# A change to a kernel

A Trainium2 kernel in raw Bass. Each change is traced through the code before it is run; then its result is given, and at the end why.

## The inputs

From the reference program:

~~~python
kernel_name = 'mk_gnn_ffn_d1_gnn_r8_481e9d'
~~~

The reference program's inputs, by name, type and shape:

~~~text
x: float32 [12500, 256]
src: int32 [200000]
dst: int32 [200000]
edge_weight: float32 [200000]
L0_gnn_W1: float32 [256, 256]
L0_gnn_b1: float32 [256]
L0_gnn_W2: float32 [256, 256]
L0_gnn_b2: float32 [256]
L0_ffn_W1: float32 [256, 1024]
L0_ffn_b1: float32 [1024]
L0_ffn_Wg: float32 [1024, 8]
L0_ffn_bg: float32 [8]
L0_ffn_Wd: float32 [8, 1024, 256]
L0_ffn_bd: float32 [8, 256]
~~~

## The kernel

This version passes the check below. Parts that the changes do not touch are left out, as marked.

~~~python
import concourse.bass as bass
from concourse import mybir
from contextlib import ExitStack
P = 128
def bass_gnn_then_routed_ffn(
    nc: bass.Bass,
    x: bass.AP,
    src: bass.AP,
    dst: bass.AP,
    edge_weight: bass.AP,
    gnn_W1: bass.AP,
    gnn_b1: bass.AP,
    gnn_W2: bass.AP,
    gnn_b2: bass.AP,
    ffn_W1: bass.AP,
    ffn_b1: bass.AP,
    ffn_Wg: bass.AP,
    ffn_bg: bass.AP,
    ffn_Wd: bass.AP,
    ffn_bd: bass.AP,
    out: bass.AP,
):
    f32, i32, i16 = mybir.dt.float32, mybir.dt.int32, mybir.dt.int16
    ALU, ACT, AX = mybir.AluOpType, mybir.ActivationFunctionType, mybir.AxisListType
    N, C = x.shape
    E = dst.shape[0]
    HID = ffn_W1.shape[1]
    NX = ffn_Wg.shape[1]
    KC = C // P
    KH = HID // P
    T = 4
    GE = T * P
    W = 96
    SLOTS = 8
    HALF = SLOTS // 2
    ITERS = -(-E // (GE * SLOTS))
    NG = ITERS * SLOTS
    NH = NG // HALF
    NB = -(-N // P)
    LAST = N - (NB - 1) * P
    NPAD = NB * P
    LEAD = 3
    DEPTH = 5
    AGG = NPAD + W
    LATE = DEPTH + 1
    NRING = 3
    HA = (NB - LATE) // 2
    CLEAR = AGG * 17 // 32
    GCH = -(-NG // P)
    AHEAD = 4
    TBL = NG + AHEAD * HALF
    FULL_ROWS = E // GE
    LAST_EDGES = E - FULL_ROWS * GE
    FIRST_GATHERS = [max(1, -(-(E - (NG - 1 - u) * GE) // P)) if E < (NG - u) * GE else T for u in range(HALF)]
    FEWER = [T - n for n in FIRST_GATHERS] + [0] * HALF
    BODY = (GCH - 1) * P
    TAILG = NG - BODY
    NT = NB + NX - 1
    QB = 4
    RING = 2 * QB
    LB = 7
    PAY = HID + C
    FAR = float(NT * P)
    PG = P + NX
    PERB = 512 // PG
    FUSED = 2 * PERB
    EPS = 1e-5
    PACK = 14
    KWIN = (N - 1) // W
    LNT = 7
    LNR = LNT * P
    LNC = NB // LNT
    RAWI = LNC // 2 + 1
    LNSHORT = LNC * LNR - N
    assert NH - 1 + LEAD >= NB and LATE + 2 * HA == NB
    assert SLOTS == 2 * HALF and HALF == 4 and NB < 256 and NPAD < (1 << PACK)
    assert NB % (2 * LB) == 0 and C + (KH - FUSED) * P <= 512 and 0 < TAILG <= 32 and FULL_ROWS > BODY
    assert NB == LNC * LNT and LNC == 2 * (RAWI - 1) and RAWI % 2 == 0 and LNC == 14 and NT % RING == 1 and NH < P
    assert ITERS % 2 == 1 and ITERS > RAWI + 2 and RAWI % 4 == 0 and E > (NG - SLOTS) * GE
    xn_d = nc.dram_tensor("xn_scratch", [N, C], f32, kind="Internal").ap()
    h1_d = nc.dram_tensor("h1_scratch", [NPAD, C], f32, kind="Internal").ap()
    gate_d = nc.dram_tensor("gate_scratch", [NB, P], f32, kind="Internal").ap()
    pay_d = nc.dram_tensor("pay_scratch", [NPAD, PAY], f32, kind="Internal").ap()
    ctx = ExitStack()
    with ctx:
        def sb(name, shape, dt=f32):
            return ctx.enter_context(nc.sbuf_tensor(name, shape, dt))
        def ps(name, shape):
            return ctx.enter_context(nc.psum_tensor(name, shape, f32))
        def sem(name):
            return ctx.enter_context(nc.semaphore(name))
        aggT = sb("aggT", [P, KC, AGG])
        rows = sb("rows", [P, SLOTS, T, C])
        tdst = sb("tdst", [P, T, TBL])
# ... lines 95 to 97 left out
        S = sb("S", [P, HALF, T, W])
# ... lines 99 to 102 left out
        wins = sb("wins", [1, NG, 2], i32)
        wg1 = sb("wg1", [P, KC, C])
        wg2 = sb("wg2", [P, KC, C])
        w1 = sb("w1", [P, KC, HID])
        identg = sb("identg", [P, KH, PG])
        b1col = sb("b1col", [P, KH])
        brow = sb("brow", [P, 2 * C + NX])
        zb = sb("zb", [P, C])
# ... lines 111 to 113 left out
        upto = sb("upto", [P, P])
        zeros = sb("zeros", [P, KC, P])
        stage = sb("stage", [P, KC, P])
        zneg = sb("zneg", [P, C])
        zexp = sb("zexp", [P, C])
        work = sb("work", [P, 16 * C])
        HT = work[:, 0:HID].rearrange("p (k n) -> p k n", k=KH)
        hid = work[:, HID:2 * HID].rearrange("p (k n) -> p k n", k=KH)
        payh = work[:, 2 * HID:3 * HID]
        w0 = 3 * HID
        xnT = work[:, w0:w0 + C].rearrange("p (k n) -> p k n", k=KC)
        xn2, x1, xb = (work[:, w0 + C * n:w0 + C * (n + 1)] for n in (1, 2, 3))
        hout = payh[:, 0:C]
# ... lines 127 to 132 left out
        LG = sb("LG", [P, NB + DEPTH + 1, NX])
        lgflat = LG[:, :, :].rearrange("p b e -> p (b e)")
        lg0 = 0
        def of_logits(*shape):
            nonlocal lg0
            n = 1
            for d in shape:
                n *= d
            lg0 += n
            assert lg0 <= (NB + DEPTH + 1) * NX
            return lgflat[:, lg0 - n:lg0]
# ... lines 144 to 159 left out
        RW = GCH * GE
        def table(n, dt=f32):
            v = flat[:, n * RW:(n + 1) * RW]
            return (v if dt is f32 else v.bitcast(dt)).rearrange("p (c e) -> p c e", c=GCH)
        rdst_i, rsrc_i, rwgt, rdst, rsrc, rrel = table(0, i32), table(1, i32), table(2), table(3), table(4), table(5)
        def gvec(n, dt=f32):
            v = flat[:, 6 * RW + n * GCH:6 * RW + (n + 1) * GCH]
            return v if dt is f32 else v.bitcast(dt)
        def grow(n, dt=f32):
            v = work[0:1, n * GCH * P:(n + 1) * GCH * P]
            return v if dt is f32 else v.bitcast(dt)
        rflat = rows[:, :, :, :].rearrange("p s t c -> p (s t c)")
        def gate(n):
            return rflat[:, n * NB * NX:(n + 1) * NB * NX].rearrange("p (b e) -> p b e", e=NX)
        def per_node(n):
            return rflat[:, 7 * NB * NX + n * NB:7 * NB * NX + (n + 1) * NB]
        wdk = flat[:, 0:NX * KH * C].rearrange("p (k xc) -> p k xc", k=KH)
        o1 = NX * KH * C
        bd = flat[:, o1:o1 + NX * C]
        o2 = o1 + NX * C
        obuf = flat[:, o2:o2 + QB * C].rearrange("p (b c) -> p b c", b=QB)
        payx = flat[:, o2 + QB * C:o2 + QB * C + QB * PAY].rearrange("p (b f) -> p b f", b=QB)
        o3 = o2 + QB * C
        lane_is = flat[:, o3:o3 + NRING * LB * P].rearrange("p (s b n) -> p s b n", s=NRING, b=LB)
        o4 = o3 + NRING * LB * P
        in_tile = [work[:, at:at + LB * NT].rearrange("p (b n) -> p b n", b=LB) for at in (0, LB * NT, 3 * HID)]
        tile_is = flat[:, o4:o4 + NRING * LB * NT].rearrange("p (s b n) -> p s b n", s=NRING, b=LB)
        HTx = work[:, 0:2 * HID].rearrange("p (b k n) -> p b k n", b=2, k=KH)
        assert KC == 2 and max(o3 + QB * PAY, o4 + NRING * LB * NT) <= KC * AGG and 6 * RW + 8 * GCH <= KC * AGG
        assert 8 * GCH * P <= 16 * C and 7 * NB * NX + 16 * NB <= SLOTS * T * C
        pA = ps("pA", [P, 2, 512])
        pZ = ps("pZ", [P, 512])
        pT = ps("pT", [P, 512])
        pB = ps("pB", [P, 1024])
        pC = ps("pC", [P, 1024])
        pOV = pZ[:, C:C + KC * W]
        pROW = (pC[0:1, 0:NG], pT[0:1, 0:NG])
        pL = pT[:, 0:NT]
        pG = pZ[0:NB, 0:P]
        pF = pC[:, :].rearrange("p (b n) -> p b n", b=2)[:, :, 0:PERB * PG].rearrange("p b (c g) -> p b c g", g=PG)
        pLG = pZ[:, C + KC * W:C + KC * W + NX]
        def group_sum(u):
            at = u % 2 * C
            return pA[:, u // 2, at:at + KC * W]
        block = ctx.enter_context(nc.Block())
        s_held = {e.engine: sem(f"held_{n}") for n, e in
                  (("sync", nc.sync), ("pool", nc.gpsimd), ("dve", nc.vector), ("act", nc.scalar))}
        s_const = sem("constants_ready")
        NCONST = 10 + sum(n > 0 for n in FEWER)
        s_rows_clear = sem("edge_rows_padded")
        s_rows = [sem(f"edge_rows_loaded_{n}") for n in ("src", "dst", "weight")]
        s_w = sem("weights_loaded")
        s_tchain = sem("dve_table_step")
        s_float = sem("edge_rows_float")
        s_rel = sem("edge_rows_relative")
        s_tT = sem("table_transposed")
        s_tcopied = sem("table_copied")
        s_gvec = sem("group_vectors_ready")
        s_grow = sem("group_rows_ready")
        s_regs = sem("register_table_ready")
        s_tbl_clear = sem("tables_cleared")
        s_st = sem("row_statistics_taken")
        s_var = sem("row_variance_ready")
        s_std = sem("row_std_ready")
        s_rstd = sem("row_rstd_ready")
        s_nmr = sem("row_scales_ready")
        s_na = sem("rows_normalised")
        s_xin = sem("x_chunk_loaded")
        s_xs = sem("x_chunk_statistics_taken")
        s_xvar = sem("x_chunk_variance_ready")
        s_xstd = sem("x_chunk_std_ready")
        s_xrstd = sem("x_chunk_rstd_ready")
        s_xnmr = sem("x_chunk_scales_ready")
# ... lines 233 to 247 left out
        s_zexp = [sem(f"Z_exp_ready_{l}") for l in range(2)]
        s_zb = [sem(f"Z_biased_{l}") for l in range(2)]
        s_zneg = [sem(f"Z_negative_part_{l}") for l in range(2)]
        s_elu = [sem(f"elu_ready_{l}") for l in range(2)]
# ... lines 252 to 264 left out
        s_gelu = sem("hidden_activated")
        s_log = sem("logits_ready")
        s_lgp = sem("logits_parts_ready")
        s_lg = sem("logits_copied")
# ... lines 269 to 299 left out
        def need(eng, semaphore, value):
            if isinstance(value, int) and value < 1:
                return
            eng.wait_ge(semaphore, value)
        def hold(eng, semaphore, value):
            if isinstance(value, int) and value < 1:
                return
            eng.wait_ge(semaphore, value)
            if not isinstance(value, int):
                eng.sem_inc(s_held[eng.engine], 1)
        class Steps:
            def __init__(self, eng, semaphore):
                self.eng, self.sem, self.base, self.n = eng, semaphore, 0, 0
            def then(self, ins, own=False):
                self.n += 1
                ins.then_inc(self.sem, 1)
                (hold if own else need)(self.eng, self.sem, self.base + self.n)
        def within(value, low, high):
            return nc.s_assert_within(value, low, high, skip_runtime_bounds_check_because=
                                      "windows end at the group's largest dst, which is below the number of nodes")
        def runs(eng, count):
            yield 0
            with eng.Fori(1, count - 1) as i:
                yield i
            yield count - 1
        def block_of(j):
            return bass.ds(j * -P + (NB - 1) * P, P)
        def flows(k, j):
            return not isinstance(j, int) or j - k < NB
        def half_flags(eng, layer, h):
            v = eng.value_load(regs[0:1, bass.ds(h, 1), 0 if layer else 3], min_val=0, max_val=(1 << 17) - 1)
            return v >> 16, (v >> 8) & 255, v & 255
        def overflow_windows(eng, g):
            ws = eng.value_load(wins[0:1, bass.ds(g, 1), 0], min_val=0, max_val=NG * P)
            we = eng.value_load(wins[0:1, bass.ds(g, 1), 1], min_val=0, max_val=NG * P)
            return ws, we
        def ticks(eng, start, end, tick):
            with eng.If(start < end):
                with eng.Fori(start, end) as j:
                    tick(nc.s_assert_within(j, 0, NB - 1, skip_runtime_bounds_check_because=
                                            "the table's last end is the number of blocks"))
        @block.sync
        def _(sp):
            tables = ((rsrc_i, src, s_rows[0]), (rdst_i, dst, s_rows[1]), (rwgt, edge_weight, s_rows[2]))
            def body(to, frm, done):
                sp.dma_start(to[:, 0:GCH - 1, :],
                             frm[0:BODY * GE].rearrange("(c p e) -> p c e", p=P, e=GE)).then_inc(done, 16)
            def tail(to, frm, done):
                sp.dma_start(to[0:FULL_ROWS - BODY, GCH - 1, :],
                             frm[BODY * GE:FULL_ROWS * GE].rearrange("(p e) -> p e", e=GE)).then_inc(done, 16)
                sp.dma_start(to[FULL_ROWS - BODY:FULL_ROWS - BODY + 1, GCH - 1, 0:LAST_EDGES],
                             frm[FULL_ROWS * GE:E].rearrange("(a e) -> a e", a=1)).then_inc(done, 16)
# ... lines 352 to 358 left out
            for to, frm in ((wg1, gnn_W1), (wg2, gnn_W2), (w1, ffn_W1),
                            (identg[:, :, P:PG], ffn_Wg)):
                sp.dma_start(to[:, :, :], frm.rearrange("(k p) n -> p k n", p=P)).then_inc(s_w, 16)
            for at, frm in ((0, gnn_b1), (C, gnn_b2), (2 * C, ffn_bg)):
# ... lines 363 to 378 left out
            def load_x(j):
                if isinstance(j, int) and j == 0:
                    sp.dma_start(xb[0:LAST, :], x[(NB - 1) * P:N, :]).then_inc(s_xb, 16)
                else:
                    sp.dma_start(xb, x[block_of(j), :]).then_inc(s_xb, 16)
# ... lines 384 to 398 left out
            for j in range(DEPTH):
                blocks_io(j, lambda: load_x(j), x1_rows=j > 0, hidden_rows=False)
            with sp.Fori(DEPTH, NB) as j:
                blocks_io(j, lambda: load_x(j))
            for j in range(NB, NB + DEPTH):
                blocks_io(j, x1_rows=j == NB)
            sp.wait_ge(s_stage[1], NB + 1)
            for k in range(KH):
                sp.dma_start(wdk[:, k, :].rearrange("p (x c) -> p x c", x=NX),
                             ffn_Wd[:, k * P:(k + 1) * P, :].rearrange("x p c -> p x c")).then_inc(s_wd, 16)
# ... lines 409 to 415 left out
        def _(pool):
# ... lines 417 to 438 left out
            def gathers(layer, source, h, quarter, first=False):
                half = quarter % 2
                for u in range(HALF):
                    s = half * HALF + u
                    if u == 0:
                        hold(pool, s_idx[layer], h + 1)
                    hold(pool, s_mm[layer], HALF * h + u + 1)
                    for t in range(FIRST_GATHERS[u] if first else T):
                        at = idx[:, quarter, u, t:t + 1]
                        pool.indirect_dma_start(rows[:, s, t, :], None, source,
                                                bass.IndirectOffsetOnAxis(at, 0))\
                            .then_inc(s_gath[layer][s], 16)
            def halves(layer, source, low, high):
                for h in range(low, high):
                    gathers(layer, source, h, h % 4)
            def rounds(layer, source, low, high):
                with pool.Fori(low // 4, high // 4) as r:
                    for n in range(4):
                        gathers(layer, source, 4 * r + (low % 4 + n), (low + n) % 4)
            RAWH = 2 * RAWI + 1
            LOOPS = (RAWH - 2) // 4 * 4 + 2
# ... lines 460 to 472 left out
            def gather(t, q, r):
                hold(pool, s_ids, t + 1)
                pool.indirect_dma_start(payx[:, q, :], None, pay_d,
                                        bass.IndirectOffsetOnAxis(ids[:, r:r + 1], 0)).then_inc(s_pg[q], 16)
            def gather_gates(t, q, r):
                pool.indirect_dma_start(gates[:, q:q + 1], None, gate_d.rearrange("b (p a) -> (b p) a", a=1),
                                        bass.IndirectOffsetOnAxis(ids[:, r:r + 1], 0)).then_inc(s_gg[q], 16)
            def scatter(t, q, r):
                hold(pool, s_o, t + 3)
                pool.indirect_dma_start(out, bass.IndirectOffsetOnAxis(ids[:, r:r + 1], 0), obuf[:, q, :],
                                        None, bounds_check=N - 1, oob_is_err=False).then_inc(s_out[q], 16)
# ... lines 484 to 499 left out
        def _(act):
            def copy_table(n):
                c = n % GCH
                cnt = P if c < GCH - 1 else TAILG
                act.wait_ge(s_tT, n + 1)
                at = NG - c * P - cnt
                act.activation((tsrc, twgt, tdst)[n // GCH][:, :, at:at + cnt],
                               pB[:, (n % 2) * 512:(n % 2 + 1) * 512].rearrange("p (t g) -> p t g", t=T)[:, :, 0:cnt],
                               ACT.Copy).then_inc(s_tcopied, 1)
# ... lines 509 to 517 left out
            def stage_block(layer, j, h):
                act.wait_ge(s_add[layer], HALF * h + HALF)
                hold(act, s_z[layer], j + 1)
                act.activation(stage[:, :, :], aggT[:, :, block_of(j)],
                               ACT.Copy).then_inc(s_stage[layer], 1)
            def exponent(layer, j):
                act.wait_ge(s_zb[layer], j + 2)
                act.wait_ge(s_elu[layer], j + 1)
                act.activation(zneg[:, :], zb[:, :], ACT.Relu, scale=-1.0).then_inc(s_zneg[layer], 1)
                act.wait_ge(s_zneg[layer], j + 1)
                act.activation(zexp[:, :], zneg[:, :], ACT.Exp, scale=-1.0).then_inc(s_zexp[layer], 1)
            def tick1(j, h):
                if flows(0, j):
                    stage_block(0, j, h)
                exponent(0, j)
                if flows(0, j):
                    hold(act, s_stage[0], j + 2)
                    act.activation(aggT[:, :, block_of(j)], zeros[:, :, :], ACT.Copy).then_inc(s_blkclear, 1)
            def tick2(j, h):
                if flows(0, j):
                    stage_block(1, j, h)
                if flows(1, j):
                    exponent(1, j)
                if flows(2, j):
                    act.wait_ge(s_var2, j + 1)
                    act.wait_ge(s_xn2, j + 1)
                    act.activation(bstd[:, 0:1], bmv[:, 1:2], ACT.Sqrt, bias=epsc[:, :]).then_inc(s_std2, 1)
                act.wait_ge(s_hback, j + 2)
                act.wait_ge(s_payfree, j + 1)
                act.activation(payh[:, 0:FUSED * P].rearrange("p (b c n) -> p b c n", b=2, n=P), pF[:, :, :, 0:P],
                               ACT.Copy)
                act.activation(payh[:, FUSED * P:], pT[:, C:C + (KH - FUSED) * P], ACT.Copy).then_inc(s_payc, 1)
                if flows(4, j):
                    act.wait_ge(s_hb, j + 2)
                    act.wait_ge(s_log, j + 2)
                    act.activation(HT, hid, ACT.Gelu).then_inc(s_gelu, 1)
            for sm in (s_stage[0], s_zexp[0], s_stage[1], s_zexp[1], s_std2, s_gelu, s_payc):
                act.sem_inc(sm, 1)
            def chunk_rows(c):
                at = c * LNR - ((c + 3) >> 4) * LNSHORT - ((c + 2) >> 4) * LNR
                return bass.ds(at if isinstance(c, int) else nc.s_assert_within(
                    at, 0, N - LNR, skip_runtime_bounds_check_because="the last chunk ends at the last row"), LNR)
            def load_chunk(c, buf):
                act.dma_start(xc[buf], x[chunk_rows(c), :].rearrange("(p t) f -> p t f", t=LNT)).then_inc(s_xin, 16)
            def row_root(pair, s):
                act.wait_ge(s_var, pair + 1)
                act.activation(std[:, s:s + 2, :], mv[:, s:s + 2, :, 1], ACT.Sqrt, bias=epsc[:, :]).then_inc(s_std, 1)
            def row_normalise(pair, s):
                act.wait_ge(s_nmr, pair + 1)
                for n in range(2):
                    for t in range(T):
                        last = act.activation(rows[:, s + n, t, :], rows[:, s + n, t, :], ACT.Identity,
                                              bias=nmr[:, s + n, t:t + 1], scale=rstd[:, s + n, t:t + 1])
                    last.then_inc(s_na, 1)
            def chunk_root(c):
                act.wait_ge(s_xvar, c + 1)
                act.activation(xstd[:, :], xmv[:, :, 1], ACT.Sqrt, bias=epsc[:, :]).then_inc(s_xstd, 1)
            def chunk_normalise(c, buf):
                act.wait_ge(s_xnmr, c + 1)
                for t in range(LNT):
                    last = act.activation(xc[buf][:, t, :], xc[buf][:, t, :], ACT.Identity,
                                          bias=xnmr[:, t:t + 1], scale=xrstd[:, t:t + 1])
                last.then_inc(s_xna, 1)
            def chunk_store(c, buf):
                hold(act, s_xna, c + 1)
                act.dma_start(xn_d[chunk_rows(c), :].rearrange("(p t) f -> p t f", t=LNT), xc[buf])\
                   .then_inc(s_xst, 16)
# ... lines 585 to 613 left out
            for layer in range(2):
                with act.Fori(0 if layer else RAWI, ITERS) as i:
                    for half in range(2):
                        h = 2 * i + half
                        _, start, end = half_flags(act, layer, h)
                        ticks(act, start, end, lambda j: (tick1, tick2)[layer](j, h))
                _, start, end = half_flags(act, layer, NH)
                ticks(act, start, end, lambda j: (tick1, tick2)[layer](j, NH))
                if layer == 0:
                    tick1(NB, None)
            act.wait_ge(s_dlog, 1)
            act.activation(gate(1)[:, LATE:, :], gate(0)[:, LATE:, :], ACT.Exp).then_inc(s_gexp, 1)
            for j in range(NB, NB + DEPTH):
                tick2(j, None)
                if j == NB + DEPTH - 2:
                    act.preload_act_table(ACT.Exp)
            act.wait_ge(s_dlog, 2)
            act.activation(gate(1)[:, 0:LATE, :], gate(0)[:, 0:LATE, :], ACT.Exp).then_inc(s_gexp, 1)
            NUM = per_node(12)
# ... lines 633 to 642 left out
            def copy_half(t, b2):
                act.wait_ge(s_eT, t + 1)
                act.wait_ge(s_y, t + 1)
                act.activation(HTx[:, b2, 0:KH // 2, :],
                               (pB, pC)[b2][:, 0:512].rearrange("p (k n) -> p k n", k=KH // 2),
                               ACT.Copy).then_inc(s_eTa, 1)
            with act.Fori(0, NT // 2) as i:
# ... lines 650 to 653 left out
        def _(dve):
# ... lines 655 to 658 left out
            def stage_idx(layer, h, at):
                to = idx[:, bass.ds(at, 1), :, :].rearrange("p a g t -> p (a g) t")
                v.tensor_copy(to, tsrc[:, :, bass.ds(h * HALF, HALF)].rearrange("p t g -> p g t"))\
                 .then_inc(s_idx[layer], 1)
            def tables():
# ... lines 664 to 670 left out
                LO, HI, D, Q = gvec(0), gvec(1), gvec(2), gvec(3)
# ... lines 672 to 695 left out
            dve.wait_ge(s_const, 4)
            v.tensor_copy(identg[:, :, 0:P], ident[:, :].unsqueeze(1).to_broadcast([P, KH, P])).then_inc(s_const, 1)
            dve.wait_ge(s_const, NCONST)
            dve.wait_ge(s_tcopied, 3 * GCH)
            dve.wait_ge(s_tbl_clear, 3)
            def build_S(layer, g, half):
                dve.wait_ge(s_mm[layer], g + (SLOTS - HALF + 1))
                for t in range(T):
                    last = v.tensor_scalar(S[:, half, t, :], iota_w[:, :], tdst[:, t, bass.ds(g, 1)],
                                           twgt[:, t, bass.ds(g, 1)], ALU.is_equal, ALU.mult)
                last.then_inc(s_S[layer], 1)
            def overflow(layer, g, base):
                ws, we = overflow_windows(dve, g)
                with dve.If(ws < we):
                    with dve.Fori(ws, we) as w:
# ... lines 711 to 720 left out
                        far = aggT[:, :, bass.ds(at, W)]
                        v.tensor_tensor(far, far, pOV.rearrange("p (k n) -> p k n", k=KC), ALU.add)\
                         .then_inc(s_ovadd[layer], 1)
                        hold(dve, s_ovadd[layer], w + 1)
            def bases_of(h, u):
                pair = dve.value_load(regs[0:1, bass.ds(h, 1), 1 + u // 2], min_val=0,
                                      max_val=(1 << 2 * PACK) - 1)
                return [nc.s_assert_within(one, 0, N - 1, skip_runtime_bounds_check_because=
                                           "a dst is below the number of nodes")
                        for one in (pair & ((1 << PACK) - 1), pair >> PACK)]
            def wide_groups(layer, h):
                hold(dve, s_add[layer], HALF * h + HALF)
                for u in range(0, HALF, 2):
                    bases = bases_of(h, u)
                    for n in range(2):
                        overflow(layer, HALF * h + u + n, bases[n])
            def pair_ready(layer, h, u):
                bases = bases_of(h, u)
                dve.wait_ge(s_mm[layer], HALF * h + u + 2 + SLOTS)
                return bases
            def add_group(layer, h, u, base):
                g = HALF * h + u
                hold(dve, s_add[layer], g + HALF)
                to = aggT[:, :, bass.ds(base, W)]
                v.tensor_tensor(to, to, group_sum(u).rearrange("p (k n) -> p k n", k=KC), ALU.add)\
                 .then_inc(s_add[layer], 1)
            def next_matrices(layer, h, u):
                for n in range(2):
                    build_S(layer, HALF * h + HALF + u + n, u + n)
            def row_statistics(pair, s, value):
                for n in range(2):
                    dve.wait_ge(s_gath[0][s + n], value - 16 * FEWER[s + n])
                    for t in range(T):
                        last = v.bn_stats(stats[:, s + n, t, :], rows[:, s + n, t, :])
                last.then_inc(s_st, 1)
                hold(dve, s_st, pair + 1)
                for n in range(2):
                    for t in range(T):
                        last = v.bn_aggr(mv[:, s + n, t, :], stats[:, s + n, t, :])
                last.then_inc(s_var, 1)
            def row_scales(pair, s):
                dve.wait_ge(s_std, pair + 1)
                v.reciprocal(rstd[:, s:s + 2, :], std[:, s:s + 2, :]).then_inc(s_rstd, 1)
                dve.wait_ge(s_rstd, pair + 1)
                v.scalar_tensor_tensor(out=nmr[:, s:s + 2, :], in0=mv[:, s:s + 2, :, 0], scalar=-1.0,
                                       in1=rstd[:, s:s + 2, :], op0=ALU.mult, op1=ALU.mult).then_inc(s_nmr, 1)
            def chunk_statistics(c, buf):
                dve.wait_ge(s_xin, 16 * (c + 1))
                for t in range(LNT):
                    last = v.bn_stats(xstats[:, t, :], xc[buf][:, t, :])
                last.then_inc(s_xs, 1)
                hold(dve, s_xs, c + 1)
                for t in range(LNT):
                    last = v.bn_aggr(xmv[:, t, :], xstats[:, t, :])
                last.then_inc(s_xvar, 1)
            def chunk_scales(c):
                dve.wait_ge(s_xstd, c + 1)
                v.reciprocal(xrstd[:, :], xstd[:, :]).then_inc(s_xrstd, 1)
                dve.wait_ge(s_xrstd, c + 1)
                v.scalar_tensor_tensor(out=xnmr[:, :], in0=xmv[:, :, 0], scalar=-1.0, in1=xrstd[:, :],
                                       op0=ALU.mult, op1=ALU.mult).then_inc(s_xnmr, 1)
            def z_biased(layer, j):
                dve.wait_ge(s_z[layer], j + 1)
                dve.wait_ge(s_zexp[layer], j + 1)
                dve.wait_ge(s_elu[layer], j + 1)
                v.tensor_tensor(zb[:, :], pZ[:, 0:C], brow[:, layer * C:(layer + 1) * C], ALU.add)\
                 .then_inc(s_zb[layer], 1)
            def elu(layer, j, to):
                dve.wait_ge(s_zneg[layer], j + 1)
                v.tensor_scalar(zb[:, :], zb[:, :], 0.0, None, ALU.max).then_inc(s_eln[layer], 1)
                if layer == 0:
                    dve.wait_ge(s_free[0], j + 1)
                dve.wait_ge(s_eln[layer], j + 1)
                dve.wait_ge(s_zexp[layer], j + 2)
                return v.scalar_tensor_tensor(out=to, in0=zexp[:, :], scalar=-1.0, in1=zb[:, :],
                                              op0=ALU.add, op1=ALU.add)
            def tick1(j):
                z_biased(0, j)
                elu(0, j, hout).then_inc(s_elu[0], 1)
            bc = Steps(dve, s_tick)
            def logits_before(j):
                dve.wait_ge(s_payc, j + 1)
                dve.wait_ge(s_log, j + 1)
                v.tensor_reduce(lgpart[:, 0, :], pF[:, :, :, P:PG].rearrange("p b c e -> p e b c"),
                                axis=AX.XY, op=ALU.add)
                v.tensor_tensor(lgpart[:, 1, :], pLG, brow[:, 2 * C:2 * C + NX], ALU.add).then_inc(s_lgp, 1)
                dve.wait_ge(s_lgp, j + 1)
                v.tensor_tensor(LG[:, bass.ds(j * -1 + (NB + DEPTH), 1), :].rearrange("p b e -> p (b e)"), lgpart[:, 0, :],
                                lgpart[:, 1, :], ALU.add).then_inc(s_lg, 1)
            def tick2(j, between=None):
                bc.base, bc.n = 3 * j, 0
                if flows(1, j):
                    z_biased(1, j)
                logits_before(j)
                if between:
                    between()
                if flows(3, j):
                    dve.wait_ge(s_xT, j + 1)
                    dve.wait_ge(s_hT, j + 1)
                    v.tensor_copy(xnT, pT[:, 0:C].rearrange("p (k n) -> p k n", k=KC)).then_inc(s_xTc, 1)
                if flows(4, j):
                    dve.wait_ge(s_hT, j + 1)
                    dve.wait_ge(s_gelu, j + 1)
                    v.tensor_tensor(hid, pB[:, :].rearrange("p (k n) -> p k n", k=KH),
                                    b1col[:, :].unsqueeze(2).to_broadcast([P, KH, P]), ALU.add).then_inc(s_hb, 1)
                if flows(1, j):
                    bc.then(elu(1, j, zb[:, :]))
                if flows(2, j):
                    dve.wait_ge(s_std2, j + 2)
                    bc.then(v.reciprocal(bstd[:, 1:2], bstd[:, 0:1]))
                    dve.wait_ge(s_xT, j + 1)
                    v.tensor_scalar(xn2, x1, bmv[:, 0:1], bstd[:, 1:2], ALU.subtract, ALU.mult).then_inc(s_xn2, 1)
                if flows(1, j):
                    dve.wait_ge(s_xb, 16 * (j + 1))
                    dve.wait_ge(s_free[1], j + 1)
                    dve.wait_ge(s_xn2, j + 2)
                    v.tensor_tensor(x1, zb[:, :], xb, ALU.add).then_inc(s_elu[1], 1)
                    dve.wait_ge(s_elu[1], j + 2)
                    bc.then(v.bn_stats(bstat[:, :], x1), own=True)
                    v.bn_aggr(bmv[:, :], bstat[:, :]).then_inc(s_var2, 1)
            for u in range(HALF):
                build_S(0, u, u)
            row_statistics(0, 0, 16 * T)
            dve.wait_ge(s_grow, 1)
            LOr, HIr, NVf, INC, STA = grow(1, i32), grow(0), grow(2), grow(3), grow(4)
            tc.then(v.tensor_copy(LOr[:, 0:NG], pROW[0]))
# ... lines 847 to 859 left out
            A, B, R = grow(5), grow(6), grow(7, i32)
            FL = grow(2)
            FLX = (grow(1), grow(2))
# ... lines 863 to 885 left out
            for word, ends, to in ((0, A1, 3), (1, A, 0)):
                F = FLX[word]
# ... lines 888 to 891 left out
            tc.then(v.memset(work[:, LNT * C:2 * HID + C], 0.0))
            tc.then(v.memset(pZ[:, :], 0.0))
            tc.then(v.memset(pT[:, 0:C], 0.0))
            v.memset(bmv[:, :], 1.0).then_inc(s_regs, 1)
            for sm in (s_zb[0], s_zb[1], s_xn2, s_hb, s_elu[0], s_elu[1], s_var2, s_xTc, s_lg):
                dve.sem_inc(sm, 1)
            dve.sem_inc(s_o, 2)
            dve.wait_ge(s_regs, 1)
            dve.wait_ge(s_aggclear, 3)
            for layer in range(2):
                if layer:
# ... lines 903 to 907 left out
                    for at in range(AHEAD):
                        stage_idx(layer, at, at)
                    tc.then(v.memset(pC[:, :], 0.0))
                dve.sem_inc(s_add[layer], HALF)
                if layer == 0:
# ... lines 913 to 940 left out
                def add_half(i, half, later):
                    h = 2 * i + half
                    ovf, start, end = half_flags(dve, layer, h)
                    with dve.If(ovf > 0):
                        wide_groups(layer, h)
                    ticks(dve, start, end, (tick1, tick2)[layer])
                    for u in range(0, HALF, 2):
                        bases = pair_ready(layer, h, u)
                        for n in range(2):
                            add_group(layer, h, u + n, bases[n])
                        if later:
                            next_matrices(layer, h, u)
# ... lines 953 to 958 left out
                _, start, end = half_flags(dve, layer, NH)
                ticks(dve, start, end, (tick1, tick2)[layer])
                if layer == 0:
                    tick1(NB)
# ... lines 963 to 966 left out
            EARLY, LAST_ONES, ALL = slice(LATE, NB), slice(0, LATE), slice(0, NB)
            def wide(a, b):
                return a[:, b].unsqueeze(2).to_broadcast([P, b.stop - b.start, NX])
            def across(a, b):
                return a.unsqueeze(1).to_broadcast([P, b.stop - b.start, NX])
            def less_max(b):
                gc.then(v.tensor_reduce(MXg[:, b], LG[:, b, :], axis=AX.X, op=ALU.max))
                v.tensor_tensor(DLg[:, b, :], LG[:, b, :], wide(MXg, b), ALU.subtract).then_inc(s_dlog, 1)
            def largest(b):
                gc.then(v.tensor_reduce(EMg[:, b], EXg[:, b, :], axis=AX.X, op=ALU.max))
                gc.then(v.tensor_tensor(SCg[:, b, :], EXg[:, b, :], wide(EMg, b), ALU.is_equal))
            def preferred(b):
                gc.then(v.tensor_tensor(SCg[:, b, :], SCg[:, b, :], across(prefer[:, :], b), ALU.mult))
                gc.then(v.tensor_reduce(SMXg[:, b], SCg[:, b, :], axis=AX.X, op=ALU.max))
            def one_choice(b):
                gc.then(v.tensor_tensor(SCg[:, b, :], SCg[:, b, :], wide(SMXg, b), ALU.is_equal))
            def valid_choice(b):
                v.tensor_tensor(OHg[:, b, :], SCg[:, b, :], wide(VAL, b), ALU.mult).then_inc(s_oh, 1)
            def gate_sums(b):
                gc.then(v.tensor_reduce(SMg[:, b], EXg[:, b, :], axis=AX.X, op=ALU.add))
                gc.then(v.reciprocal(RSg[:, b], SMg[:, b]))
            def running(experts, b):
                for e in experts:
                    last = v.tensor_tensor_scan(INCg[:, b, e], CNTg[:, b, e], CNTg[:, b, e], 0.0, ALU.add, ALU.bypass)
                gc.then(last)
            def chosen_places(b):
                gc.then(v.tensor_tensor(PLg[:, b, :], PLg[:, b, :], OHg[:, b, :], ALU.mult))
                gc.then(v.tensor_reduce(ATg[:, b], PLg[:, b, :], axis=AX.X, op=ALU.add))
            dve.wait_ge(s_lg, NB + 1)
            dve.wait_ge(s_mm[1], NG + SLOTS)
            less_max(EARLY)
            gc.then(v.tensor_scalar(VAL, node[:, :], float(N), None, ALU.is_lt))
            gc.then(v.tensor_scalar(FARV, VAL, -FAR, FAR, ALU.mult, ALU.add))
            gc.then(v.tensor_scalar(NUM, node[:, :], -float(N), None, ALU.add))
            tick2(NB)
            dve.wait_ge(s_gexp, 1)
            tick2(NB + 1, lambda: largest(EARLY))
            preferred(EARLY)
            tick2(NB + 2, lambda: one_choice(EARLY))
            valid_choice(EARLY)
            tick2(NB + 3, lambda: gate_sums(EARLY))
            tick2(NB + 4)
            dve.wait_ge(s_rank, 1)
            for n in range(2):
                last = v.tensor_copy(CNTg[:, LATE + n * HA:LATE + (n + 1) * HA, :],
                                     pA[:, n, 0:HA * NX].rearrange("p (b e) -> p b e", e=NX))
            last.then_inc(s_cnt, 1)
            dve.wait_ge(s_cnt, 1)
            running(range(0, 5), EARLY)
            logits_before(NB + DEPTH)
            dve.wait_ge(s_lg, NB + DEPTH + 2)
            less_max(LAST_ONES)
            running(range(5, NX), EARLY)
            dve.wait_ge(s_gexp, 2)
            largest(LAST_ONES)
            preferred(LAST_ONES)
            one_choice(LAST_ONES)
            valid_choice(LAST_ONES)
            dve.wait_ge(s_rank, 2)
            for n in range(2):
                b = slice(LATE + n * HA, LATE + (n + 1) * HA)
                last = v.tensor_tensor(PLg[:, b, :], INCg[:, b, :],
                                       pA[:, n, 0:HA * NX].rearrange("p (b e) -> p b e", e=NX), ALU.add)
            gc.then(last)
            chosen_places(EARLY)
            dve.wait_ge(s_rank, 3)
            late_counts, late_ranks = (p[:, 0:LATE * NX].rearrange("p (b e) -> p b e", e=NX) for p in (pC, pB))
            gc.then(v.tensor_copy(CNTg[:, 0:LATE, :], late_counts))
            gc.then(v.tensor_tensor(CNTg[:, 0, :], CNTg[:, 0, :], INCg[:, NB - 1, :], ALU.add))
            running(range(NX), LAST_ONES)
            n_e, tiles, ends, starts, first = (zexp[:, 8 * n:8 * n + NX] for n in range(5))
# ... lines 1038 to 1061 left out
                def blocks(a, width):
                    return a[:, c * LB:c * LB + LB].unsqueeze(2).to_broadcast([P, LB, width])
# ... lines 1064 to 1073 left out
            def stage_ids(t, r):
                v.tensor_copy(ids[:, r:r + 1], lists[:, bass.ds(t, 1)]).then_inc(s_ids, 1)
# ... lines 1076 to 1083 left out
            v.tensor_scalar(etab[0:1, :], ex, float(C), None, ALU.mult).then_inc(s_etr, 1)
            dve.wait_ge(s_wd, 16 * (KH + 1))
            dve.wait_ge(s_etr, 1)
            def copy_half(t, b2):
                dve.wait_ge(s_eT, t + 1)
                v.tensor_copy(HTx[:, b2, KH // 2:KH, :],
                              (pB, pC)[b2][:, 512:1024].rearrange("p (k n) -> p k n", k=KH // 2)).then_inc(s_eTd, 1)
            def output(t, q, nth):
                ec = dve.value_load(etab[0:1, bass.ds(t, 1)], min_val=0, max_val=(NX - 1) * C)
                dve.wait_ge(s_y, t + 3)
                v.tensor_tensor(obuf[:, q, :], pA[:, q % 2, 0:C], bd[:, bass.ds(ec, C)], ALU.add).then_inc(s_yb, 1)
                dve.wait_ge(s_gg[q], 16 * nth)
                dve.wait_ge(s_yb, t + 1)
                v.scalar_tensor_tensor(out=obuf[:, q, :], in0=obuf[:, q, :], scalar=gates[:, q:q + 1],
                                       in1=payx[:, q, HID:PAY], op0=ALU.mult, op1=ALU.add).then_inc(s_o, 1)
# ... lines 1099 to 1110 left out
        def _(pe):
            mm = nc.tensor.matmul
            for layer in range(2):
                pe.sem_inc(s_mm[layer], SLOTS)
            pe.wait_ge(s_const, 4)
            def transposed(n, rowtable, c):
                cnt = P if c < GCH - 1 else TAILG
                need(pe, s_tcopied, n - 1)
                for t in range(T):
                    at = (n % 2) * 512 + t * P
                    last = nc.tensor.transpose(pB[:, at:at + cnt], rowtable[0:cnt, c, t * P:(t + 1) * P],
                                               flip[0:cnt, P - cnt:P])
                last.then_inc(s_tT, 1)
# ... lines 1124 to 1133 left out
            for c in range(GCH):
                cnt = P if c < GCH - 1 else TAILG
                at = NG - c * P - cnt
                for to, vector in zip(pROW, (gvec(0), gvec(3))):
                    last = mm(to[:, at:at + cnt], vector[0:cnt, c:c + 1], flip[0:cnt, P - cnt:P],
                              start=True, stop=True)
            last.then_inc(s_grow, 1)
            pe.wait_ge(s_tcopied, 3 * GCH)
            pe.wait_ge(s_regs, 1)
            pe.wait_ge(s_const, NCONST)
            for sm in (s_xT, s_hT, s_z[0], s_z[1], s_log, s_hback):
                pe.sem_inc(sm, 1)
            pe.sem_inc(s_y, 2)
            def products(slot, Sx, to, semaphore):
                for k in range(KC):
                    for t in range(T):
                        last = mm(to[:, k * W:(k + 1) * W], rows[:, slot, t, k * P:(k + 1) * P], Sx[:, t, :],
                                  start=(t == 0), stop=(t == T - 1))
                last.then_inc(semaphore, 1)
            def z_part(layer, j):
                wg = (wg1, wg2)[layer]
                pe.wait_ge(s_stage[layer], j + 2)
                pe.wait_ge(s_zb[layer], j + 2)
                for k in range(KC):
                    last = mm(pZ[:, 0:C], stage[:, k, :], wg[:, k, :], start=(k == 0), stop=(k == KC - 1))
                last.then_inc(s_z[layer], 1)
            def tick1(j):
                z_part(0, j)
            def tick2(j):
                if flows(4, j - 1):
                    pe.wait_ge(s_gelu, j + 1)
                pe.wait_ge(s_payc, j + 1)
                pe.wait_ge(s_lg, j + 2)
                for m in range(FUSED):
                    mm(pF[:, m // PERB, m % PERB, :], HT[:, m, :], identg[:, m, :], start=True, stop=True)
                if flows(3, j):
                    pe.wait_ge(s_xTc, j + 2)
                for m in range(FUSED, KH):
                    at = C + (m - FUSED) * P
                    last = nc.tensor.transpose(pT[:, at:at + P], HT[:, m, :], ident[:, :])
                last.then_inc(s_hback, 1)
                if flows(1, j):
                    pe.wait_ge(s_zb[1], j + 2)
                for m in range(FUSED, KH):
                    last = mm(pLG, HT[:, m, :], identg[:, m, P:PG], start=(m == FUSED), stop=(m == KH - 1))
                last.then_inc(s_log, 1)
                if flows(3, j):
                    pe.wait_ge(s_hb, j + 2)
                    for m in range(KH):
                        for k in range(KC):
                            last = mm(pB[:, m * P:(m + 1) * P], w1[:, k, m * P:(m + 1) * P], xnT[:, k, :],
                                      start=(k == 0), stop=(k == KC - 1))
                    last.then_inc(s_hT, 1)
                if flows(0, j):
                    z_part(1, j)
                if flows(2, j):
                    pe.wait_ge(s_xn2, j + 2)
                    pe.wait_ge(s_payc, j + 2)
                    for k in range(KC):
                        last = nc.tensor.transpose(pT[:, k * P:(k + 1) * P], xn2[:, k * P:(k + 1) * P], ident[:, :])
                    last.then_inc(s_xT, 1)
            def rows_ready(layer, i, h, u, half, raw):
                if raw:
                    pe.wait_ge(s_na, HALF * h + u + 1)
                else:
                    pe.wait_ge(s_gath[layer][half * HALF + u], (i + 1) * (16 * T) - 16 * FEWER[half * HALF + u])
            def half_of(layer, i, half, raw, tick):
                h = 2 * i + half
                ovf, start, end = half_flags(pe, layer, h)
                with pe.If(ovf > 0):
                    for u in range(HALF):
                        ws, we = overflow_windows(pe, HALF * h + u)
                        with pe.If(ws < we):
                            with pe.Fori(ws, we) as w:
                                rows_ready(layer, i, h, u, half, raw)
                                pe.wait_ge(s_ovS[layer], w + 1)
                                products(half * HALF + u, Sov, pOV, s_ovmm[layer])
                            pe.wait_ge(s_ovadd[layer], we)
# ... lines 1212 to 1224 left out
            pe.wait_ge(s_na, HALF * (2 * RAWI + 1))
            for layer, tick in ((0, tick1), (1, tick2)):
                with pe.Fori(0 if layer else RAWI, ITERS) as i:
                    for half in range(2):
# ... lines 1229 to 1231 left out
            def early(what, n):
                b = slice(LATE + n * HA, LATE + (n + 1) * HA)
                return mm(pA[:, n, 0:HA * NX], what[:, :], gate(3)[:, b, :].rearrange("p b e -> p (b e)"),
                          start=True, stop=True)
            def late(to, what):
                return mm(to[:, 0:LATE * NX], what[:, :], gate(3)[:, 0:LATE, :].rearrange("p b e -> p (b e)"),
                          start=True, stop=True)
            for j in range(NB, NB + DEPTH):
                tick2(j)
                if j == NB + DEPTH - 2:
                    pe.wait_ge(s_oh, 1)
# ... lines 1243 to 1252 left out
            late(pB, upto)
            late(pC, ones).then_inc(s_rank, 1)
            pe.wait_ge(s_xTc, NB + 3)
            for c in range(NB // LB):
# ... lines 1257 to 1259 left out
                for k in range(LB):
                    last = mm(pL, lane_is[:, n, k, :], tile_is[:, n, k, :],
                              start=(c == 0 and k == 0), stop=(c == NB // LB - 1 and k == LB - 1))
                last.then_inc(s_lmm, 1)
            pe.wait_ge(s_gfin, 1)
            nc.tensor.transpose(pG, per_node(4), ident[:, :]).then_inc(s_gT, 1)
            pe.wait_ge(s_wd, 16 * (KH + 1))
            pe.wait_ge(s_etr, 1)
            def transpose_tile(i, q):
                pe.wait_ge(s_pg[q], 16 * (i + 1))
                for m in range(KH):
                    last = nc.tensor.transpose((pB, pC)[q % 2][:, m * P:(m + 1) * P],
                                               payx[:, q, m * P:(m + 1) * P], ident[:, :])
                last.then_inc(s_eT, 1)
            def expert(t, q):
                ec = pe.value_load(etab[0:1, bass.ds(t, 1)], min_val=0, max_val=(NX - 1) * C)
                pe.wait_ge(s_o, t + 1)
                pe.wait_ge(s_eTa, t + 1)
                pe.wait_ge(s_eTd, t + 1)
                for m in range(KH):
                    last = mm(pA[:, q % 2, 0:C], HTx[:, q % 2, m, :], wdk[:, m, bass.ds(ec, C)],
                              start=(m == 0), stop=(m == KH - 1))
                last.then_inc(s_y, 1)
            transpose_tile(0, 0)
# ... lines 1284 to 1288 left out
_INS = ['x', 'src', 'dst', 'edge_weight', 'L0_gnn_W1', 'L0_gnn_b1', 'L0_gnn_W2', 'L0_gnn_b2',
        'L0_ffn_W1', 'L0_ffn_b1', 'L0_ffn_Wg', 'L0_ffn_bg', 'L0_ffn_Wd', 'L0_ffn_bd']
def kernel(**inputs):
# ... lines 1292 to 1297 left out
    for name in _INS:
        a = _np.ascontiguousarray(inputs[name])
        arrays[f"in_{name}_dram"] = a
        args.append(nc.dram_tensor(f"in_{name}_dram", a.shape, _mybir.dt.from_np(a.dtype), kind="ExternalInput").ap())
    args.append(nc.dram_tensor("out_0_dram", inputs['x'].shape, _mybir.dt.float32, kind="ExternalOutput").ap())
# ... lines 1303 to 1307 left out
~~~

## The check

Each version is built for the chip and then run in the instruction-level simulator with its race detector on. The run must end, and the outputs must be finite and agree with the reference within bounds. A version can fail by a data race, a semaphore race, a deadlock, NaN or inf, wrong values, a read of memory that it has not written, or a refusal by the build. The simulator fills memory that was never written with NaN and refuses most reads of bytes that still belong to an earlier tile. The race detector takes semaphore waits and drains, with what follows from them, as order. Queue order serves between TensorE's matmuls and transposes, except in the row-tile case below; on another engine it does not order a compute instruction's write after an earlier compute instruction's read, whatever the distance. It also counts as data races, when nothing orders them, two engines on one PSUM bank and 32-partition quadrant, reads included; two matmuls from different row tiles of one tiling mode into one bank and quadrant; and two Pool instructions in which different Q7 cores both read or both write the same 16 partitions, the cores being counted from each operand's start partition. A wait on an engine's compute instruction covers its earlier compute instructions. Most reads of SBUF or PSUM bytes last written under another tensor's name are refused, padding included.

## Change 1, to the kernel above

~~~diff
--- before.py
+++ after.py
@@ -197,7 +197,7 @@
         pL = pT[:, 0:NT]
         pG = pZ[0:NB, 0:P]
         pF = pC[:, :].rearrange("p (b n) -> p b n", b=2)[:, :, 0:PERB * PG].rearrange("p b (c g) -> p b c g", g=PG)
-        pLG = pZ[:, C + KC * W:C + KC * W + NX]
+        pLG = pC[:, 512 - NX:512]
         def group_sum(u):
             at = u % 2 * C
             return pA[:, u // 2, at:at + KC * W]
@@ -809,9 +809,9 @@
                                 lgpart[:, 1, :], ALU.add).then_inc(s_lg, 1)
             def tick2(j, between=None):
                 bc.base, bc.n = 3 * j, 0
+                logits_before(j)
                 if flows(1, j):
                     z_biased(1, j)
-                logits_before(j)
                 if between:
                     between()
                 if flows(3, j):
@@ -1000,9 +1000,11 @@
             gc.then(v.tensor_scalar(NUM, node[:, :], -float(N), None, ALU.add))
             tick2(NB)
             dve.wait_ge(s_gexp, 1)
-            tick2(NB + 1, lambda: largest(EARLY))
+            tick2(NB + 1)
+            largest(EARLY)
             preferred(EARLY)
-            tick2(NB + 2, lambda: one_choice(EARLY))
+            tick2(NB + 2)
+            one_choice(EARLY)
             valid_choice(EARLY)
             tick2(NB + 3, lambda: gate_sums(EARLY))
             tick2(NB + 4)
@@ -1166,17 +1168,15 @@
                 pe.wait_ge(s_lg, j + 2)
                 for m in range(FUSED):
                     mm(pF[:, m // PERB, m % PERB, :], HT[:, m, :], identg[:, m, :], start=True, stop=True)
+                for m in range(FUSED, KH):
+                    last = mm(pLG, HT[:, m, :], identg[:, m, P:PG], start=(m == FUSED), stop=(m == KH - 1))
+                last.then_inc(s_log, 1)
                 if flows(3, j):
                     pe.wait_ge(s_xTc, j + 2)
                 for m in range(FUSED, KH):
                     at = C + (m - FUSED) * P
                     last = nc.tensor.transpose(pT[:, at:at + P], HT[:, m, :], ident[:, :])
                 last.then_inc(s_hback, 1)
-                if flows(1, j):
-                    pe.wait_ge(s_zb[1], j + 2)
-                for m in range(FUSED, KH):
-                    last = mm(pLG, HT[:, m, :], identg[:, m, P:PG], start=(m == FUSED), stop=(m == KH - 1))
-                last.then_inc(s_log, 1)
                 if flows(3, j):
                     pe.wait_ge(s_hb, j + 2)
                     for m in range(KH):
~~~

### Trace

1. The hunks, in order.
- `pLG` moves from `pZ[:, 448:448+NX]` to `pC[:, 512-NX:512]`, bank 0 of pC.
- DVE `tick2` runs `logits_before(j)` before `z_biased(1, j)`.
- In the epilogue, `largest(EARLY)` and `one_choice(EARLY)` move from inside ticks NB+1 and NB+2 to after them.
- On PE, the pLG matmuls and the `s_log` increment move ahead of the pT transposes, and the `s_zb[1]` wait before them goes.

2. Do the new columns overlap pF? KC = 2 gives C = 256. With `work` holding 3·HID + 4·C = 16·C, HID = 1024 and KH = 8. The 8-column slots in `zexp` bound NX by 8. At NX = 8, PG = 136, PERB = 3, FUSED = 6, so pF takes columns 0:408 of each bank and pLG takes 504:512. They are disjoint and inside one 2 KiB bank.

3. Accumulation bits: m = 6 has start=True and clears bank 0's bits; m = 7 adds. The Trainium skill's PSUM page says a second opened group can clear an unfinished one. Here the three bank 0 pF matmuls are each start and stop, issued beforehand, and only bits are cleared, not their data. No other matmul stands between m = 6 and m = 7.

4. First read of pLG: at j = 0 DVE waits `s_payc` 1 and `s_log` 1, both preset, and reads pC[:, 504:512] before any matmul has written there. Who wrote it? `tc.then(v.memset(pC[:, :], 0.0))` at the start of layer 1 covers all 1024 columns and is waited. The value is zero, as pF's is.

5. Bank 0 of pC among three engines, middle tick j = 10. DVE reads after `s_payc` 11 (ACT tick 9's copies are over) and `s_log` 11 (PE tick 9's pF and pLG). Its add then raises `s_lg` to 12. PE tick 10 waits `s_payc` 11 and `s_lg` 12, then writes pF and pLG. ACT waits `s_hback` 12, raised by the later transpose, which covers pLG too. ACT raises `s_payc` to 12 after both copies. Every pair has an edge.

6. `s_log` now fires before the transposes that read HT. Can Gelu overwrite HT beneath them? ACT's Gelu waits `s_log` j+2, which no longer suffices alone. However, ACT has already executed `act.wait_ge(s_hback, j + 2)` in the same tick, without condition, and that increment is on the last HT reader. Covered.

7. lgpart on DVE: tick j writes it again after tick j-1's final add read it, and queue order does not serve. `s_log` j+1 comes from PE tick j-1, which waited `s_lg` j+1, raised by that very add. This holds without the earlier `z_biased`.

8. The removed `s_zb[1]` wait: which pZ writes relied on it? `z_part(1, j)` has its own `pe.wait_ge(s_zb[layer], j + 2)`. At j = NB no z_part runs, and PE next writes pZ through pG, after `s_gfin`, late in DVE's work. Overflow products into pOV wait `s_ovS`, raised by DVE for the later group's Sov; DVE's earlier pZ read precedes it and is covered. Exact overflow lines are partly left out.

9. Cycle check, tick j. DVE's `logits_before(j)` needs only ticks j-1 of ACT and PE. `z_biased` then needs `s_z` j+1, `s_zexp` j+1 and `s_elu` j+1, again previous ticks. ACT's exponent needs `s_zb` j+2, given afterwards. PE needs `s_lg` j+2, then `s_xTc` j+2, which DVE gives after waits on tick j-1 values. At j = 0 presets satisfy all of these. The last tick, NB+4, skips z, xTc and hb; `logits_before(NB+5)` waits `s_log` NB+6 and `s_payc` NB+6, which PE and ACT tick NB+4 reach.

10. zb reuse: `z_biased` still waits `s_elu` j+1, raised by the add that read zb. Moving it later loosens nothing.

11. Epilogue: the `gc.then` sequence stays largest, preferred, one_choice, each waited. `s_gexp` 1 is waited before tick NB+1. PE's `s_oh` 1 wait follows PE tick NB+3, while DVE gives it before its own tick NB+3, so neither blocks the other. `between` stays None where omitted.

12. After the ticks `late(pC, ones)` rewrites bank 0. Its waits lie in omitted lines, but its gate(3) operand comes from DVE choices after `logits_before(NB + DEPTH)`, whose pF and pLG reads precede the same `s_lg`.

13. Nothing stays open. The riskiest new access is PE's pLG write in pC bank 0 against ACT's and DVE's pF reads, closed by `pe.wait_ge(s_payc, j + 1)` and `pe.wait_ge(s_lg, j + 2)`; next is early `s_log`, closed by the `s_hback` wait. The forecast is a pass.

Verdict before the run: it passes the check (chance of passing: 92 in 100).

### Result

The version passed the check.

## Why change 1 passed

A near version failed with a data race:

~~~text
PsumBankConflict: PSUM bank conflict (core 0): DVE READ(pZ) and the earlier PE WRITE(pZ) both use PSUM bank 2, partitions 0-31, and nothing orders them: the earlier instruction is PE instruction #3480 and engine DVE is only synchronized with PE instructions through #3462.
Prior Instruction I-17217 :  PE Matmult out=[dt.float32@pZ_set:[[512, 128], [1, 256]]] in=[dt.float32@wg2_set+256:[[512, 128], [1, 256]], dt.float32@stage_set+128:[[256, 128], [1, 128]]] start_tensor_calc=False stop_tensor_calc=True tile_size=(128, 128) tile_position=(0, 0)  update:S[Z_ready_1]++1
[cut]
~~~

From that version to this one:

~~~diff
--- before.py
+++ after.py
@@ -198,5 +198,5 @@
         pG = pZ[0:NB, 0:P]
         pF = pC[:, :].rearrange("p (b n) -> p b n", b=2)[:, :, 0:PERB * PG].rearrange("p b (c g) -> p b c g", g=PG)
-        pLG = pZ[:, C + KC * W:C + KC * W + NX]
+        pLG = pC[:, 512 - NX:512]
         def group_sum(u):
             at = u % 2 * C
@@ -1169,4 +1169,7 @@
                 for m in range(FUSED):
                     mm(pF[:, m // PERB, m % PERB, :], HT[:, m, :], identg[:, m, :], start=True, stop=True)
+                for m in range(FUSED, KH):
+                    last = mm(pLG, HT[:, m, :], identg[:, m, P:PG], start=(m == FUSED), stop=(m == KH - 1))
+                last.then_inc(s_log, 1)
                 if flows(3, j):
                     pe.wait_ge(s_xTc, j + 2)
@@ -1175,9 +1178,4 @@
                     last = nc.tensor.transpose(pT[:, at:at + P], HT[:, m, :], ident[:, :])
                 last.then_inc(s_hback, 1)
-                if flows(1, j):
-                    pe.wait_ge(s_zb[1], j + 2)
-                for m in range(FUSED, KH):
-                    last = mm(pLG, HT[:, m, :], identg[:, m, P:PG], start=(m == FUSED), stop=(m == KH - 1))
-                last.then_inc(s_log, 1)
                 if flows(3, j):
                     pe.wait_ge(s_hb, j + 2)
~~~

The easiest place to break was DVE's read of `pLG`, now ahead of `z_biased`. In PE `tick2`, `s_log` rises before `z_part(1, j)` writes `pZ`. In the first kernel `dve.wait_ge(s_z[layer], j + 1)` came before the `pLG` read and ordered it after the previous tick's z_part.

The near version already read `pLG` first, but from `pZ`. DVE then knew PE only through #3462, likely the `s_log` matmul. From there the 8·2 = 16 `w1` matmuls and the two of z_part end at #3480, which the message shows updating `Z_ready_1`. The DVE reader is not printed. It is the add taking `pLG`: z_biased waits for `s_z`, and `pLG` is the only DVE read of `pZ` that the repair moves. Different columns do not help: the message and the PSUM page go by bank and 32-partition quadrant.

`pLG = pC[:, 512 - NX:512]` takes the read out of that bank. In its new bank, PE writes after `pe.wait_ge(s_payc, j + 1)` and `pe.wait_ge(s_lg, j + 2)`, DVE reads after `s_payc` and `s_log`, and PE writes nothing to pC between `s_log` and its next `s_lg` wait. ACT's pF copy waits for `s_hback`, which in turn follows DVE's read through `s_lg`.

On a chip. No chip run of this version is shown, and a pass in the simulator leaves that open.

The trace in hindsight. The forecast was right. Step 5 decided it: at tick 10 the waits on `s_payc` 11, `s_log` 11, `s_lg` 12 and `s_hback` 12 recount correctly. Steps 2 to 4 support it: pF ends at column 408, `pLG` starts at 504, and the memset covers the first read. Step 1 listed the reorder on DVE, but the trace never said that it takes the `pLG` read ahead of the `s_z` wait, which made the bank change necessary; step 8 looked at pZ only from PE's side. Step 12 rests on left-out waits and the unseen link between `gate(3)` and the choices; step 8's overflow remark is also partly unseen. The run settles both doubts for the simulator, as far as this input executes those paths.

To carry over. When a PSUM read is moved ahead of another read whose wait used to cover it, list every access of the other engine to that bank after the semaphore that remains, reads and other columns included. If the buffer also moves to another bank, repeat the list there for all engines.
